# A change to a kernel

A Trainium2 kernel in Tile. Each change is traced through the code before it is run; then its result is given, and at the end why.

## The inputs

From the reference program:

~~~python
kernel_name = 'mk_perceiver_d4_seqx_r4_c9b012'
~~~

The reference program's inputs, by name, type and shape:

~~~text
x: float32 [32, 32, 256]
ctx_768: float32 [32, 257, 192]
L0_xattn_Wq: float32 [256, 256]
L0_xattn_bq: float32 [256]
L0_xattn_Wk: float32 [192, 256]
L0_xattn_bk: float32 [256]
L0_xattn_Wv: float32 [192, 256]
L0_xattn_bv: float32 [256]
L0_xattn_Wo: float32 [256, 256]
L0_xattn_bo: float32 [256]
L0_attn_Wq: float32 [256, 256]
L0_attn_Wk: float32 [256, 256]
L0_attn_Wv: float32 [256, 256]
L0_attn_Wo: float32 [256, 256]
L0_attn_Wqp: float32 [256, 256]
L0_attn_Wkp: float32 [256, 256]
L0_attn_lambda_raw: float32 [16]
L0_ffn_gate_w: float32 [256, 8]
L0_ffn_gate_b: float32 [8]
L0_ffn_w1: float32 [8, 256, 1024]
L0_ffn_b1: float32 [8, 1024]
L0_ffn_w2: float32 [8, 1024, 256]
L0_ffn_b2: float32 [8, 256]
L1_xattn_Wq: float32 [256, 256]
L1_xattn_bq: float32 [256]
L1_xattn_Wk: float32 [192, 256]
L1_xattn_bk: float32 [256]
L1_xattn_Wv: float32 [192, 256]
L1_xattn_bv: float32 [256]
L1_xattn_Wo: float32 [256, 256]
L1_xattn_bo: float32 [256]
L1_attn_w_qkv: float32 [256, 768]
L1_attn_w_out: float32 [256, 256]
L1_attn_b_out: float32 [256]
L1_attn_gamma: float32 [256]
L1_attn_beta: float32 [256]
L1_ffn_gate: float32 [256, 16]
L1_ffn_W1: float32 [16, 256, 512]
L1_ffn_b1: float32 [16, 512]
L1_ffn_W2: float32 [16, 512, 256]
L1_ffn_b2: float32 [16, 256]
L2_xattn_Wq: float32 [256, 512]
L2_xattn_Wk: float32 [192, 512]
L2_xattn_Wv: float32 [192, 512]
L2_xattn_Wo: float32 [512, 256]
L2_xattn_bo: float32 [256]
L2_attn_attention_mask: int32 [4, 512]
L2_attn_ln_attn_g: float32 [256]
L2_attn_ln_attn_b: float32 [256]
L2_attn_Wq: float32 [256, 256]
L2_attn_bq: float32 [256]
L2_attn_Wk: float32 [256, 256]
L2_attn_bk: float32 [256]
L2_attn_Wv: float32 [256, 256]
L2_attn_bv: float32 [256]
L2_attn_ln_conv_g: float32 [256]
L2_attn_ln_conv_b: float32 [256]
L2_attn_conv_w: float32 [256, 64, 4]
L2_attn_conv_b: float32 [256]
L2_attn_ln_boom_g: float32 [256]
L2_attn_ln_boom_b: float32 [256]
L2_attn_Wb: float32 [1024, 256]
L2_attn_bb: float32 [1024]
L2_attn_Wu: float32 [256, 1024]
L2_attn_bu: float32 [256]
L2_ffn_Wr: float32 [256, 8]
L2_ffn_br: float32 [8]
L2_ffn_W1: float32 [8, 256, 256]
L2_ffn_b1: float32 [8, 256]
L2_ffn_W2: float32 [8, 256, 256]
L2_ffn_b2: float32 [8, 256]
L3_xattn_Wq: float32 [256, 256]
L3_xattn_bq: float32 [256]
L3_xattn_Wk: float32 [192, 256]
L3_xattn_bk: float32 [256]
L3_xattn_Wv: float32 [192, 256]
L3_xattn_bv: float32 [256]
L3_attn_Wq: float32 [256, 16, 16]
L3_attn_Wk: float32 [256, 16, 16]
L3_attn_Wv: float32 [256, 16, 16]
L3_attn_Wout: float32 [16, 16, 256]
L3_ffn_qw: float32 [256, 256]
L3_ffn_qb: float32 [256]
L3_ffn_kw: float32 [256, 64]
L3_ffn_kb: float32 [64]
L3_ffn_vw: float32 [256, 64]
L3_ffn_vb: float32 [64]
L3_ffn_ow: float32 [256, 256]
L3_ffn_ob: float32 [256]
L3_ffn_gate_w: float32 [256, 8]
L3_ffn_w1: float32 [8, 256, 512]
L3_ffn_w2: float32 [8, 512, 256]
L3_ffn_norm1_w: float32 [256]
L3_ffn_norm2_w: float32 [256]
~~~

## The kernel

This version passes the check below. Parts that the changes do not touch are left out, as marked.

~~~python
from contextlib import ExitStack
import concourse.bass as bass
import concourse.tile as tile
from concourse import mybir
from concourse.masks import make_identity
from concourse._compat import with_exitstack
F32 = mybir.dt.float32
U32 = mybir.dt.uint32
AF = mybir.ActivationFunctionType
ALU = mybir.AluOpType
AX = mybir.AxisListType
PSUM = bass.MemoryType.PSUM
P = 128
B, S, D = 32, 32, 256
NT = B * S // P
NH = 2
HT = NT // NH
DC = 192
LK = 257
CH = ((0, 86), (86, 86), (172, 85))
CAPACITY = int(1.25 * (B * S) * 2 / 8)
MOST_ROWS = 16 * 384
EPS = 1e-5
CONST_COLS = {"hm16": 8, "hm64": 2, "bd16": 128, "causal": 32, "tri": 128, "stri": 128, "grp": 128, "cnt": 1, "tie8": 64, "tie16": 256}
COLS = [
# ... lines 26 to 31 left out
def _offsets(sizes):
    at, out = 0, {}
    for name, n in sizes:
        out[name] = slice(at, at + n)
        at += n
    return out, at
CONST_AT, N_CONST = _offsets(CONST_COLS.items())
COL_AT, N_COLS = _offsets(COLS)
class Kernel:
    def __init__(self, ctx, tc, a):
        self.tc, self.nc, self.a = tc, tc.nc, a
        self.n = 0
        self.flip = 0
        pool = lambda name, **k: ctx.enter_context(tc.tile_pool(name=name, **k))
        self.const = pool("const", bufs=1)
        self.wts = pool("wts", bufs=2)
        self.act = pool("act", bufs=2)
        self.small = pool("small", bufs=4)
        self.ps_m = pool("ps_m", bufs=2, space=PSUM)
        self.ps_s = pool("ps_s", bufs=2, space=PSUM)
        self.ps_t = pool("ps_t", bufs=2, space=PSUM)
# ... lines 53 to 55 left out
    def t(self, pool, shape, tag, bufs=None):
        self.n += 1
        kw = {} if bufs is None else {"bufs": bufs}
        return pool.tile(list(shape), F32, tag=tag, name=f"{tag}_{self.n}", **kw)
    def tu(self, pool, shape, tag, bufs=None):
        self.n += 1
        return pool.tile(list(shape), U32, tag=tag, name=f"{tag}_{self.n}", bufs=bufs)
    def mm_ps(self):
        return self.t(self.ps_m, [P, 512], "mm")
    def sc_ps(self):
        return self.t(self.ps_s, [P, 2, 512], "sc")
    def tp_ps(self):
        return self.t(self.ps_t, [P, 512], "tp")
    def mm(self, out, lhsT, rhs, start=True, stop=True):
        self.nc.tensor.matmul(out, lhsT, rhs, start=start, stop=stop)
    def copy(self, out, in_):
        self.flip ^= 1
        if self.flip:
            self.nc.vector.tensor_copy(out, in_)
        else:
            self.nc.scalar.copy(out, in_)
    def col(self, name, i):
        s = COL_AT[name].start + i
        return self.cols[:, s : s + 1]
    def cst(self, name):
        return self.consts[:, CONST_AT[name]]
    def load_w(self, ap, tag="w", bufs=8):
        k, n = ap.shape
        w = self.t(self.wts, [P, k // P, n], tag, bufs)
        self.nc.sync.dma_start(w, ap.rearrange("(c p) n -> p c n", p=P))
        return w
    def load_wc(self, ap, tag="w", bufs=8):
        n = ap.shape[1]
        w = self.t(self.wts, [P, 2, n], tag, bufs)
        self.nc.sync.dma_start(w[:, 0, :], ap[0:P, :])
        self.nc.sync.dma_start(w[0:64, 1, :], ap[P:DC, :])
        self.nc.sync.dma_start(w[64:P, 1, :], ap[P:DC, :])
        return w
    def load_row(self, name):
        ap = self.a[name]
        n = ap.shape[-1]
        w = self.t(self.wts, [P, n], "row", 6)
        self.nc.sync.dma_start(w, ap.partition_broadcast(P))
        return w
    def rsqrt(self, var, n, eps, scale=1.0):
        nc = self.nc
        a = self.t(self.small, [P, n], "rs_a")
# ... lines 103 to 112 left out
    def setup(self):
        nc, a = self.nc, self.a
        self.ident = self.t(self.const, [P, P], "ident")
# ... lines 116 to 121 left out
        for i in range(NT):
            xi = self.t(self.const, [P, D], f"x{i}")
            nc.sync.dma_start(xi, a["x"][i * P : (i + 1) * P, :])
            self.x.append(xi)
        self.consts = self.t(self.const, [P, N_CONST], "consts")
        nc.scalar.dma_start(self.consts, a["consts"])
        self.seq = self.t(self.const, [P, 16], "seq")
        nc.vector.reduce_sum(self.seq, self.cst("tie16").rearrange("p (e o) -> p e o", o=16), axis=AX.X)
        self.cols = self.t(self.const, [P, N_COLS], "cols")
        nc.scalar.dma_start(self.cols, a["cols"])
    def clear_places(self):
        z = self.t(self.act, [P, D], "h", 4)
        self.nc.gpsimd.memset(z, 0.0)
        for i in range(MOST_ROWS // (8 * P)):
            self.nc.sync.dma_start(self.xg[i * 8 * P : (i + 1) * 8 * P, :].rearrange("(p j) d -> p j d", j=8), z.unsqueeze(1).to_broadcast([P, 8, D]))
    def load_ctx(self):
        nc, a = self.nc, self.a
        self.ctxA = self.t(self.const, [P, B * LK], "ctxA")
        self.ctxB = self.t(self.const, [P, B // 2 * LK], "ctxB")
        n = 4 * LK
        for g in range(8):
            s = slice(g * n, (g + 1) * n)
            nc.scalar.dma_start(self.ctxA[:, s], a["ctxT"][0:P, s])
            r = slice(64 * (g // 4), 64 * (g // 4) + 64)
            sb = slice(g % 4 * n, (g % 4 + 1) * n)
            nc.scalar.dma_start(self.ctxB[r, sb], a["ctxT"][P:DC, s])
    def transpose_tile(self, src, dst, c0, gb=None):
        nc = self.nc
        tp = self.tp_ps()
        for c in range(2):
            nc.tensor.transpose(tp[:, c * P : (c + 1) * P], src[:, c * P : (c + 1) * P], self.ident)
        if gb is None:
            self.copy(dst[:, :, c0 : c0 + P], tp[:, 0:256].rearrange("p (c t) -> p c t", c=2))
        else:
            for c in range(2):
                nc.vector.tensor_scalar(
                    dst[:, c, c0 : c0 + P], tp[:, c * P : (c + 1) * P], self.col(gb[0], c), self.col(gb[1], c), ALU.mult, ALU.add
                )
    def norm(self, src, dst=None):
        nc = self.nc
        mv = self.t(self.small, [P, HT, 2], "mv")
        for i in range(HT):
            st = self.t(self.small, [P, 6], "st")
            nc.vector.bn_stats(st, src[i])
            nc.vector.bn_aggr(mv[:, i, :], st)
        rstd = self.rsqrt(mv[:, :, 1], HT, EPS)
        out = []
        for i in range(HT):
            h = dst[i] if dst else self.t(self.act, [P, D], "h", 4)
            nc.vector.tensor_scalar(h, src[i], mv[:, i, 0:1], rstd[:, i : i + 1], ALU.subtract, ALU.mult)
            out.append(h)
        return out
    def norm_T(self, src, dst=None, gb=None):
        halves = []
        for hf in range(NH):
            hT = self.t(self.act, [P, 2, 512], "hT", 3)
            s = slice(hf * HT, (hf + 1) * HT)
            for i, h in enumerate(self.norm(src[s], dst[s] if dst else None)):
                self.transpose_tile(h, hT, i * P, gb)
            halves.append(hT)
        return halves
    def project_T(self, dst, hT, w, nc_out, bias=None, func=AF.Identity):
        for f in range(nc_out):
            ps = self.mm_ps()
            for c in range(2):
                self.mm(ps, w[:, c, f * P : (f + 1) * P], hT[:, c, :], c == 0, c == 1)
            if bias is None and func is AF.Identity:
                self.copy(dst[:, f, :], ps)
            elif bias is None:
                self.nc.scalar.activation(dst[:, f, :], ps, func)
            else:
                self.nc.scalar.activation(dst[:, f, :], ps, func, bias=self.col(bias, f))
    def project_out(self, aT, w, n_in):
        ps = self.mm_ps()
        for c in range(n_in):
            self.mm(ps[:, 0:D], aT(c), w[:, c, :], c == 0, c == n_in - 1)
        return ps[:, 0:D]
    def add_row(self, row):
        for i in range(NT):
            self.nc.gpsimd.tensor_tensor(self.x[i], self.x[i], row, ALU.add)
    def kv_keys(self, b):
        r = slice(64 * (b // 16), 64 * (b // 16) + 64)
        return (slice(b * LK, (b + 1) * LK), r, slice(b % 16 * LK, (b % 16 + 1) * LK))
    def keys_T(self, b, w, nf, bias, pool):
        s, r, sb = self.kv_keys(b)
        kt = self.t(pool, [P, nf, LK], "kt", 2)
        for f in range(nf):
            ps = self.mm_ps()
            fs = slice(f * P, (f + 1) * P)
            self.mm(ps[:, 0:LK], w[:, 0, fs], self.ctxA[:, s], True, False)
            self.mm(ps[:, 0:LK], w[r, 1, fs], self.ctxB[r, sb], False, True)
            if bias is not None:
                self.nc.scalar.activation(kt[:, f, :], ps[:, 0:LK], AF.Identity, bias=self.col(bias, f))
            else:
                self.copy(kt[:, f, :], ps[:, 0:LK])
        return kt
    def values(self, b, w, n, row, v):
        nc = self.nc
        s, r, sb = self.kv_keys(b)
        for j, (k0, kn) in enumerate(CH):
            ps = self.mm_ps()
            self.mm(ps[0:kn, 0:n], self.ctxA[:, s.start + k0 : s.start + k0 + kn], w[:, 0, :], True, False)
            self.mm(ps[0:kn, 0:n], self.ctxB[r, sb.start + k0 : sb.start + k0 + kn], w[r, 1, :], False, True)
            if row is not None:
                nc.vector.tensor_tensor(v[0:kn, j, :], ps[0:kn, 0:n], row[0:kn, :], ALU.add)
            else:
                self.copy(v[0:kn, j, :], ps[0:kn, 0:n])
    def zeroed(self, pool, shape, tag):
        out = []
        for i in range(2):
            z = self.t(pool, shape, f"{tag}{i}", 1)
            self.nc.gpsimd.memset(z, 0.0)
            out.append(z)
        return out
    def softmax_row(self, src, p, g, scale, mx, sm):
        self.nc.scalar.activation(p[:, g, :], src, AF.Exp, bias=mx[:, g : g + 1], scale=scale, accum_out=sm[:, g : g + 1])
    def probs_T(self, p, ng, pT):
        for j, (k0, kn) in enumerate(CH):
            tp = self.tp_ps()
            for g in range(ng):
                self.nc.tensor.transpose(tp[0:kn, g * P : (g + 1) * P], p[:, g, k0 : k0 + kn], self.ident)
            self.copy(pT[0:kn, j, :], tp[0:kn, 0 : ng * P])
    def xattn_heads(self, L, heads, clip=None):
        nc, a, tc = self.nc, self.a, self.tc
        hd = 16 if heads == 16 else 64
        nf = heads * hd // P
        hpc = P // hd
        ng = heads * S // P
        scale = heads ** -0.5 if hd == 16 else hd ** -0.5
        mask = self.cst("hm16" if hd == 16 else "hm64")
        biased = hd == 16
        pre = f"L{L}_xattn_"
        one, two = (("w", 8), ("w", 8)) if nf == 2 else (("e1", 2), ("e2", 2))
        wq = self.load_w(a[pre + "Wq"], *one)
        wk = self.load_wc(a[pre + "Wk"], *one)
        wv = self.load_wc(a[pre + "Wv"], *two)
        wo = self.load_w(a[pre + "Wo"], *two)
        bo = self.load_row(pre + "bo")
        bv = self.load_row(pre + "bv") if biased else None
        with ExitStack() as st:
            wk_ = st.enter_context(tc.tile_pool(name=f"xa{L}", bufs=2))
# ... lines 263 to 271 left out
            guard = self.nan_guard(pre, wv, wk_) if clip else None
            def front(b):
                hf, c0 = b // 16, b % 16 * S
                qb = self.t(wk_, [P, nf, hpc, S], "qb", 2)
                nc.gpsimd.tensor_tensor(
                    qb,
                    qT[hf][:, :, c0 : c0 + S].unsqueeze(2).to_broadcast([P, nf, hpc, S]),
                    mask.unsqueeze(1).unsqueeze(3).to_broadcast([P, nf, hpc, S]),
                    ALU.mult,
                )
                kt = self.keys_T(b, wk, nf, pre + "bk" if biased else None, wk_)
                self.values(b, wv, nf * P, bv, vz[b % 2])
                p = self.t(wk_, [P, ng, LK], "p", 2)
                mx = self.t(self.small, [P, 4], "mx")
                sm = self.t(self.small, [P, 4], "sm")
                for gp in range(ng // 2):
                    sc = self.sc_ps()
                    for g2 in range(2):
                        g = 2 * gp + g2
                        if hd == 16:
                            self.mm(sc[:, g2, 0:LK], qb[:, g // 2, g % 2 * 4 : g % 2 * 4 + 4, :], kt[:, g // 2, :])
                        else:
                            for h2 in range(2):
                                self.mm(sc[64 * h2 : 64 * h2 + 64, g2, 0:LK], qb[:, 2 * g + h2, :, :], kt[:, 2 * g + h2, :])
                    gs = slice(2 * gp, 2 * gp + 2)
                    src = sc[:, :, 0:LK]
                    if clip:
                        src = guard["clip"](b, gp, src, clip / scale)
                    nc.vector.reduce_max(mx[:, gs], src, axis=AX.X)
                    nc.vector.tensor_scalar(mx[:, gs], mx[:, gs], -scale, None, ALU.mult)
                    for g2 in range(2):
                        self.softmax_row(src[:, g2, :], p, 2 * gp + g2, scale, mx, sm)
                rs = self.t(self.small, [P, 4], "rs")
                nc.vector.reciprocal(rs[:, 0:ng], sm[:, 0:ng])
                for g in range(ng):
                    nc.vector.tensor_scalar(p[:, g, :], p[:, g, :], rs[:, g : g + 1], None, ALU.mult)
                return p
            def back(b, p):
                hf, c0 = b // 16, b % 16 * S
                v, pT = vz[b % 2], pz[b % 2]
                self.probs_T(p, ng, pT)
                n = hpc * S
                ps = self.mm_ps()
                for f in range(nf):
                    for j in range(3):
                        self.mm(ps[:, f * n : (f + 1) * n], v[:, j, f * P : (f + 1) * P], pT[:, j, f * n : (f + 1) * n], j == 0, j == 2)
                own = self.t(wk_, [P, nf, hpc, S], "own", 2)
                nc.vector.tensor_tensor(
                    own,
                    ps[:, 0 : nf * n].rearrange("p (f h q) -> p f h q", f=nf, h=hpc),
                    mask.unsqueeze(1).unsqueeze(3).to_broadcast([P, nf, hpc, S]),
                    ALU.mult,
                )
                nc.vector.tensor_reduce(qT[hf][:, :, c0 : c0 + S], own.rearrange("p f h q -> p f q h"), AX.X, ALU.add)
            def project(hf):
                for i in range(HT):
                    ps = self.project_out(lambda c: qT[hf][:, c, i * P : (i + 1) * P], wo, nf)
                    xi = self.x[hf * HT + i]
                    nc.vector.tensor_tensor(xi, ps, xi, ALU.add)
            before = None
            for b in range(B):
                p = front(b)
                if before is not None:
                    back(b - 1, before)
                    if b == B // 2 and not guard:
                        project(0)
                before = p
            back(B - 1, before)
            if guard:
                guard["end"](qT)
                project(0)
            project(1)
    def nan_guard(self, pre, wv, pool):
        nc = self.nc
        count = self.t(pool, [P, B * 2], "count", 1)
        meanA = self.t(pool, [P, B], "meanA", 1)
        nc.vector.tensor_reduce(meanA, self.ctxA.rearrange("p (b k) -> p b k", k=LK), AX.X, ALU.add)
        meanB = self.t(pool, [P, B // 2], "meanB", 1)
        nc.vector.tensor_reduce(meanB, self.ctxB.rearrange("p (b k) -> p b k", k=LK), AX.X, ALU.add)
        vmean = self.t(pool, [P, 2, B], "vmean", 1)
        for f in range(2):
            fs = slice(f * P, (f + 1) * P)
            ps = self.sc_ps()
            for hf in range(NH):
                bs, r = slice(hf * 16, hf * 16 + 16), slice(hf * 64, hf * 64 + 64)
                self.mm(ps[:, hf, 0:16], wv[:, 0, fs], meanA[:, bs], True, False)
                self.mm(ps[:, hf, 0:16], wv[r, 1, fs], meanB[r, :], False, True)
                nc.scalar.activation(vmean[:, f, bs], ps[:, hf, 0:16], AF.Identity, bias=self.col(pre + "bv_", f), scale=1.0 / LK)
        def clip(b, gp, src, most):
            junk = self.t(pool, [P, 2, LK], "junk", 1)
            nc.vector.tensor_scalar(junk, src, float("inf"), 0.0, ALU.is_le, ALU.add, accum_out=count[:, 2 * b + gp : 2 * b + gp + 1])
            held = self.t(pool, [P, 2, LK], "held", 2)
            nc.vector.tensor_scalar(held, src, most, -most, ALU.min, ALU.max)
            return held
        def end(aT):
            row = self.t(self.small, [P, 1], "row_n")
            nc.vector.reduce_sum(row, count, axis=AX.X)
            ps = self.mm_ps()
            self.mm(ps[:, 0:1], self.ones, row)
            bad = self.t(self.small, [P, 1], "bad")
            nc.vector.tensor_scalar(bad, ps[:, 0:1], float(B * 16 * S * LK) - 0.5, None, ALU.is_lt)
            for hf in range(NH):
                for f in range(2):
                    nc.vector.copy_predicated(
                        aT[hf][:, f, :].rearrange("p (b q) -> p b q", q=S),
                        bad.bitcast(U32).unsqueeze(2).to_broadcast([P, 16, S]),
                        vmean[:, f, hf * 16 : hf * 16 + 16].unsqueeze(2).to_broadcast([P, 16, S]),
                    )
        return {"clip": clip, "end": end}
    def xattn_one(self):
        nc, a, tc = self.nc, self.a, self.tc
        pre = "L3_xattn_"
        wq, wk, wv = self.load_w(a[pre + "Wq"]), self.load_wc(a[pre + "Wk"]), self.load_wc(a[pre + "Wv"])
        bv = self.load_row(pre + "bv")
        scale = D ** -0.5
        with ExitStack() as st:
            wk_ = st.enter_context(tc.tile_pool(name="xa3", bufs=2))
            vz = [z for n in range(4) for z in self.zeroed(wk_, [P, 3, D], f"v{n}")]
            pz = self.zeroed(wk_, [P, 3, P], "pT")
            hT = self.norm_T(self.x)
            qT = []
            for hf in range(NH):
                q = self.t(wk_, [P, 2, 512], "qT", 2)
                self.project_T(q, hT[hf], wq, 2, pre + "bq")
                qT.append(q)
            def front(i):
                sc = self.sc_ps()
                for b4 in range(4):
                    b = 4 * i + b4
                    kt = self.keys_T(b, wk, 2, pre + "bk", wk_)
                    self.values(b, wv, D, bv, vz[b % 8])
                    c0 = b % 16 * S
                    for f in range(2):
                        self.mm(sc[b4 * S : b4 * S + S, 0, 0:LK], qT[b // 16][:, f, c0 : c0 + S], kt[:, f, :], f == 0, f == 1)
                p = self.t(wk_, [P, 1, LK], "p", 2)
                mx = self.t(self.small, [P, 4], "mx")
                sm = self.t(self.small, [P, 4], "sm")
                nc.vector.reduce_max(mx[:, 0:1], sc[:, 0, 0:LK], axis=AX.X)
                nc.vector.tensor_scalar(mx[:, 0:1], mx[:, 0:1], -scale, None, ALU.mult)
                self.softmax_row(sc[:, 0, 0:LK], p, 0, scale, mx, sm)
                rs = self.t(self.small, [P, 4], "rs")
                nc.vector.reciprocal(rs[:, 0:1], sm[:, 0:1])
                return p, rs
            def back(i, p, rs):
                pT = pz[i % 2]
                self.probs_T(p, 1, pT)
                ps = self.mm_ps()
                for j in range(3):
                    for b4 in range(4):
                        s = slice(b4 * S, b4 * S + S)
                        self.mm(ps[s, 0:D], pT[:, j, s], vz[(4 * i + b4) % 8][:, j, :], j == 0, j == 2)
                nc.vector.scalar_tensor_tensor(self.x[i], ps[:, 0:D], rs[:, 0:1], self.x[i], ALU.mult, ALU.add)
            before = None
            for i in range(NT):
                got = front(i)
                if before is not None:
                    back(i - 1, *before)
                before = got
            back(NT - 1, *before)
    def self_attn(self, pool, hf, parts, hT, wv, bv, soften, wo, end):
        nc = self.nc
        mask = self.cst("hm16").unsqueeze(1).unsqueeze(3).to_broadcast([P, 4, 8, S])
        n = 0
        for i in range(HT):
            ts = slice(i * P, (i + 1) * P)
            v = self.t(pool, [P, D], "sv", 2)
            ps = self.mm_ps()
            for c in range(2):
                self.mm(ps[:, 0:D], hT[:, c, ts], wv[:, c, :], c == 0, c == 1)
            if bv is None:
                self.copy(v, ps[:, 0:D])
            else:
                nc.vector.tensor_tensor(v, ps[:, 0:D], bv, ALU.add)
            sT = self.mm_ps()
            for f in range(2):
# ... lines 447 to 473 left out
            end(hf * HT + i, self.project_out(lambda c: oT[:, c, :], wo, 2))
    def soft_max(self, scale, causal):
        nc = self.nc
        mask = self.cst("causal").unsqueeze(1).to_broadcast([P, 16, S])
        def soften(sc):
            if causal:
                nc.vector.scalar_tensor_tensor(sc, sc, scale, mask, ALU.mult, ALU.add)
            by = 1.0 if causal else scale
            r = self.t(self.small, [P, 16], "sm_r")
            nc.vector.reduce_max(r, sc, axis=AX.X)
            nc.vector.tensor_tensor(sc, sc, r.unsqueeze(2).to_broadcast([P, 16, S]), ALU.subtract)
            nc.scalar.activation(sc, sc, AF.Exp, scale=by)
            nc.vector.reduce_sum(r, sc, axis=AX.X)
            nc.vector.reciprocal(r, r)
            nc.gpsimd.tensor_tensor(sc, sc, r.unsqueeze(2).to_broadcast([P, 16, S]), ALU.mult)
        return soften
    def relu_kernel(self, scale):
        nc = self.nc
        def soften(sc):
            nc.vector.tensor_scalar(sc, sc, 0.0, scale, ALU.max, ALU.mult)
            r = self.t(self.small, [P, 16], "sm_r")
            nc.vector.reduce_sum(r, sc, axis=AX.X)
            nc.vector.tensor_scalar(r, r, 1e-6, None, ALU.add)
            nc.vector.reciprocal(r, r)
            nc.gpsimd.tensor_tensor(sc, sc, r.unsqueeze(2).to_broadcast([P, 16, S]), ALU.mult)
        return soften
    def onto_x(self, i, ps):
        self.nc.vector.tensor_tensor(self.x[i], ps, self.x[i], ALU.add)
    def l0_attn(self):
        nc, a, tc = self.nc, self.a, self.tc
        w = {n: self.load_w(a["L0_attn_" + n]) for n in ("Wq", "Wqp", "Wk", "Wkp", "Wv", "Wo")}
        hT = self.norm_T(self.x)
# ... lines 506 to 508 left out
        with ExitStack() as st:
            pool = st.enter_context(tc.tile_pool(name="sa0", bufs=1))
            W = [P, 2, 512]
            def phases(hf, wt, wp, by, which):
                t = self.t(pool, W, which + "t", 1)
                self.project_T(t, hT[hf], wt, 2)
# ... lines 515 to 547 left out
    def rsqrt_wide(self, pool, ps):
        nc = self.nc
        m = self.t(pool, [P, 512], "rw_m", 1)
        nc.vector.tensor_scalar(m, ps, 1.0 / 16, 1e-6, ALU.mult, ALU.add)
        r = self.t(pool, [P, 512], "rw_r", 2)
        nc.scalar.activation(r, m, AF.Sqrt)
        nc.vector.reciprocal(r, r)
        u = self.t(pool, [P, 512], "rw_u", 1)
        nc.gpsimd.tensor_tensor(u, r, r, ALU.mult)
        nc.vector.scalar_tensor_tensor(u, u, -0.5, m, ALU.mult, ALU.mult)
        nc.vector.scalar_tensor_tensor(r, u, 1.5, r, ALU.add, ALU.mult)
        return r
    def qk_attn(self, pre, names, hT, bq, bk, bv, soften, end):
        a, tc = self.a, self.tc
        w = [self.load_w(a[pre + n]) for n in names]
        with ExitStack() as st:
            pool = st.enter_context(tc.tile_pool(name="sa" + pre, bufs=2))
            for hf in range(NH):
                q = self.t(pool, [P, 2, 512], "q", 2)
                self.project_T(q, hT[hf], w[0], 2, bq)
                k = self.t(pool, [P, 2, 512], "k", 2)
                self.project_T(k, hT[hf], w[1], 2, bk)
                self.self_attn(pool, hf, [(q, k)], hT[hf], w[2], bv, soften, w[3], end)
    def l3_attn(self):
        self.qk_attn("L3_attn_", ("Wq", "Wk", "Wv", "Wout"), self.norm_T(self.x), None, None, None, self.soft_max(0.25, True), self.onto_x)
    def l1_attn(self):
        nc, tc = self.nc, self.tc
        gamma, beta, bo = (self.load_row("L1_attn_" + n) for n in ("gamma", "beta", "b_out"))
        with ExitStack() as st:
            pool = st.enter_context(tc.tile_pool(name="l1a", bufs=1))
            y = [self.t(pool, [P, D], f"y{i}", 1) for i in range(NT)]
            hT = self.norm_T(self.x, y)
            for i in range(NT):
                nc.gpsimd.tensor_tensor(y[i], y[i], bo, ALU.add)
            def end(i, ps):
                nc.vector.tensor_tensor(y[i], ps, y[i], ALU.add)
            self.qk_attn("L1_attn_", ("Wq", "Wk", "Wv", "w_out"), hT, None, None, None, self.relu_kernel(0.25), end)
            for hf in range(NH):
                s = slice(hf * HT, (hf + 1) * HT)
                for yi, xi in zip(self.norm(y[s], y[s]), self.x[s]):
                    nc.gpsimd.tensor_tensor(yi, yi, gamma, ALU.mult)
                    nc.vector.tensor_tensor(yi, yi, beta, ALU.add)
                    nc.vector.tensor_tensor(xi, xi, yi, ALU.add)
    def gates(self, hT, w, E, row=None):
        nc = self.nc
        lg = self.t(self.small, [P, NT, E], "lg", 1)
        for hf in range(NH):
# ... lines 595 to 605 left out
    def top(self, pool, lg, E, k):
        nc = self.nc
        W = [P, NT, E, E]
# ... lines 609 to 617 left out
        before = self.t(self.small, [P, NT, E], "top_n", 1)
        nc.vector.reduce_sum(before, gt, axis=AX.X)
        m = self.t(self.small, [P, NT, E], "top_m", 1)
        nc.vector.tensor_scalar(m, before, k - 0.5, None, ALU.is_lt)
        self.before = before
        return m
    def weights_of(self, lg, m, E, floor=None):
        nc = self.nc
        W = [P, NT, E]
        r = self.t(self.small, [P, NT], "wo_r", 1)
        nc.vector.reduce_max(r, lg, axis=AX.X)
# ... lines 629 to 636 left out
        nc.vector.reduce_sum(r, e, axis=AX.X)
# ... lines 638 to 642 left out
    def moe(self, pool, hT, E, H, w1, w2, b1, func, comb, acc, b2=None):
# ... lines 644 to 656 left out
        def second(e, hf, hid, w):
            for i in range(HT):
                ps = self.mm_ps()
                for m in range(nm):
                    self.mm(ps[:, 0:D], hid[:, m, i * P : (i + 1) * P], w[:, m, :], m == 0, m == nm - 1)
                t = hf * HT + i
                nc.vector.scalar_tensor_tensor(acc[t], ps[:, 0:D], comb[:, t, e : e + 1], acc[t], ALU.mult, ALU.add)
        before = None
# ... lines 665 to 680 left out
    def ranks(self, m, E):
        nc = self.nc
        W = [P, NT, E]
        flat = lambda v: v.rearrange("p t e -> p (t e)")
        ps = self.mm_ps()
# ... lines 686 to 695 left out
    def places(self, pool, rank, comb, E, K, cap):
        nc = self.nc
        W, WK = [P, NT, E], [P, NT, K, E]
        seq = self.seq
        eid = seq[:, 0:E].unsqueeze(1).to_broadcast(W)
        held = self.t(pool, W, "pl_held", 1)
        nc.vector.tensor_scalar(held, rank, cap - 1.0, None, ALU.min)
        at = self.t(pool, W, "pl_at", 1)
# ... lines 704 to 729 left out
        to, of, by = self.places(pool, rank, comb, E, K, cap)
        rows = E * cap
# ... lines 732 to 773 left out
        before = None
# ... lines 775 to 818 left out
    def rest(self, hT, E, H, cap, w1, w2, b1, func, rank, total, comb, acc, b2):
        nc, tc = self.nc, self.tc
        late = self.t(self.small, [P, NT, E], "late", 1)
        nc.vector.scalar_tensor_tensor(late, rank, cap - 0.5, comb, ALU.is_gt, ALU.mult)
        top = self.t(self.small, [P, 1], "most", 1)
        nc.vector.reduce_max(top, total, axis=AX.X)
        flag = self.tu(self.small, [P, 1], "flag", 1)
        nc.vector.tensor_scalar(flag, top, cap + 0.5, None, ALU.is_gt)
        more = nc.values_load(flag[0:1, 0:1], min_val=0, max_val=1, skip_runtime_bounds_check_because="a comparison's result")
        with tc.If(more > 0), tc.tile_pool(name=f"rest{self.n}", bufs=1) as pool:
            self.moe(pool, hT, E, H, w1, w2, b1, func, late, acc, b2)
    def apart(self, group, ins):
        ins = getattr(ins, "ins", ins)
        self.tc.declare_no_dep(ins, group=group, reason="different rows")
        self.tc.add_to_no_dep_group(group, ins)
    def l0_ffn(self):
        a = self.a
        with ExitStack() as st:
            pool = st.enter_context(self.tc.tile_pool(name="f0", bufs=1))
# ... lines 838 to 847 left out
    def l1_ffn(self):
        a = self.a
        with ExitStack() as st:
            pool = st.enter_context(self.tc.tile_pool(name="f1", bufs=1))
            gw = self.load_w(a["L1_ffn_gate"], "gw", 1)
            h = [self.t(pool, [P, D], f"h{i}", 1) for i in range(NT)]
            hT = self.norm_T(self.x, h)
            lg = self.gates(hT, gw, 16)
            m = self.top(pool, lg, 16, 3)
            comb = self.weights_of(lg, m, 16, 1e-12)
            net = (a["L1_ffn_W1"], a["L1_ffn_W2"], "L1_ffn_b1", AF.Relu)
            counts = self.moe_rows(pool, h, 16, 512, 3, 384, *net, m, comb, self.x, a["L1_ffn_b2"])
        self.rest(hT, 16, 512, 384, *net, *counts, comb, self.x, a["L1_ffn_b2"])
    def l2_ffn(self):
        nc, a = self.nc, self.a
        with ExitStack() as st:
            pool = st.enter_context(self.tc.tile_pool(name="f2", bufs=1))
            gw = self.load_w(a["L2_ffn_Wr"], "gw", 1)
            gb = self.load_row("L2_ffn_br")
            hT = self.norm_T(self.x)
            lg = self.gates(hT, gw, 8, gb)
            m = self.top(pool, lg, 8, 2)
            ps = self.mm_ps()
            self.mm(ps[:, 0 : NT * 8], self.cst("grp"), m.rearrange("p t e -> p (t e)"))
            comb = self.t(self.small, [P, NT, 8], "wo_e", 1)
            nc.vector.tensor_scalar(comb, ps[:, 0 : NT * 8].rearrange("p (t e) -> p t e", e=8), 0.5, None, ALU.mult)
            self.moe(pool, hT, 8, 256, a["L2_ffn_W1"], a["L2_ffn_W2"], "L2_ffn_b1", AF.Gelu, comb, self.x, a["L2_ffn_b2"])
    def l2_attn(self):
        nc, a, tc = self.nc, self.a, self.tc
        pre = "L2_attn_"
        wq, wk, wv = (self.load_w(a[pre + n]) for n in ("Wq", "Wk", "Wv"))
        rows = {n: self.load_row(pre + n) for n in ("conv_b", "bq", "bk", "bv", "bu")}
# ... lines 880 to 882 left out
        with ExitStack() as st:
            pool = st.enter_context(tc.tile_pool(name="l2a", bufs=1))
# ... lines 885 to 949 left out
    def rms_half(self, tiles, row):
        nc = self.nc
        ss = self.t(self.small, [P, HT], "rms_s")
        for i, s in enumerate(tiles):
            sq = self.t(self.act, [P, D], "h", 4)
            nc.scalar.activation(sq, s, AF.Square, accum_out=ss[:, i : i + 1])
        r = self.rsqrt(ss, HT, 1e-6, 1.0 / D)
        for i, s in enumerate(tiles):
            nc.vector.scalar_tensor_tensor(s, s, r[:, i : i + 1], row, ALU.mult, ALU.mult)
    def l3_ffn(self):
        nc, a, tc = self.nc, self.a, self.tc
        pre = "L3_ffn_"
        vb, ob, n1, n2 = (self.load_row(pre + n) for n in ("vb", "ob", "norm1_w", "norm2_w"))
        gw = self.load_w(a[pre + "gate_w"], "gw", 1)
        with ExitStack() as st:
            pool = st.enter_context(tc.tile_pool(name="f3", bufs=1))
# ... lines 966 to 969 left out
            def end(i, ps):
                nc.vector.tensor_tensor(src[i], ps, src[i], ALU.add)
# ... lines 972 to 980 left out
            pool = st.enter_context(tc.tile_pool(name="f3m", bufs=1))
            W = [P, NT, 8]
# ... lines 983 to 990 left out
            nc.vector.tensor_scalar(r, r, 1e-6, None, ALU.add)
            nc.vector.reciprocal(r, r)
            nc.vector.tensor_tensor(comb, comb, r.unsqueeze(2).to_broadcast(W), ALU.mult)
            self.moe_rows(pool, src, 8, 512, 2, CAPACITY, a[pre + "w1"], a[pre + "w2"], None, AF.Gelu, m, comb, src)
            for hf in range(NH):
                half = src[hf * HT : (hf + 1) * HT]
                self.rms_half(half, n2)
                for s, x in zip(half, self.x[hf * HT : (hf + 1) * HT]):
                    nc.gpsimd.tensor_tensor(x, x, s, ALU.add)
@with_exitstack
def tile_perceiver(ctx: ExitStack, tc: tile.TileContext, a: dict, out: bass.AP):
    k = Kernel(ctx, tc, a)
    k.setup()
    k.load_ctx()
    k.clear_places()
    k.xattn_heads(0, 16)
    k.l0_attn()
    k.l0_ffn()
    k.xattn_heads(1, 16, clip=1e4)
    k.l1_attn()
    k.l1_ffn()
    k.xattn_heads(2, 8)
    k.l2_attn()
    k.l2_ffn()
    k.xattn_one()
    k.l3_attn()
    k.l3_ffn()
    for i in range(NT):
        tc.nc.sync.dma_start(out[i * P : (i + 1) * P, :], k.x[i])
def _constants():
    import numpy as np
    p = np.arange(P)
    e8, e16 = np.arange(8), np.arange(16)
    same = p[:, None] // S == p[None, :] // S
# ... lines 1025 to 1060 left out
def kernel(**inputs):
    import concourse.bacc as bacc
    from concourse.bass_utils import run_bass_kernel_spmd
    arrays = _layout(inputs)
    nc = bacc.Bacc("TRN2", target_bir_lowering=False, num_devices=1)
    a = {k: nc.dram_tensor(f"in_{k}", v.shape, mybir.dt.from_np(v.dtype), kind="ExternalInput").ap() for k, v in arrays.items()}
    out = nc.dram_tensor("out", (B * S, D), F32, kind="ExternalOutput").ap()
    with tile.TileContext(nc) as tc:
        tile_perceiver(tc, a, out)
    r = run_bass_kernel_spmd(nc, [{f"in_{k}": v for k, v in arrays.items()}], core_ids=[0])
    return r.results[0]["out"].reshape(B, S, D)
~~~

## The check

Each version is built for the chip and then run in the instruction-level simulator with its race detector on. The run must end, and the outputs must be finite and agree with the reference within bounds. A version can fail by a data race, a semaphore race, a deadlock, NaN or inf, wrong values, a read of memory that it has not written, or a refusal by the build. The simulator fills memory that was never written with NaN and refuses most reads of bytes that still belong to an earlier tile. Tile gives a tile its slot at its first write; tiles of one tag take their slots in the order in which the code first writes them, while other ready work may be reordered; a deadlock over slots is found when the kernel is built.

## Change 1, to the kernel above

~~~diff
--- before.py
+++ after.py
@@ -142,9 +142,24 @@
         for g in range(8):
             s = slice(g * n, (g + 1) * n)
             nc.scalar.dma_start(self.ctxA[:, s], a["ctxT"][0:P, s])
-            r = slice(64 * (g // 4), 64 * (g // 4) + 64)
-            sb = slice(g % 4 * n, (g % 4 + 1) * n)
-            nc.scalar.dma_start(self.ctxB[r, sb], a["ctxT"][P:DC, s])
+            rest = a["ctxT"][P:DC, s].rearrange("p (i o k) -> p o i k", o=2, k=LK)
+            for odd in range(2):
+                nc.scalar.dma_start(
+                    self.ctxB[64 * odd : 64 * odd + 64, g * 2 * LK : (g + 1) * 2 * LK].rearrange("p (i k) -> p i k", k=LK), rest[:, odd]
+                )
+    def relate_ctx(self):
+        nc = self.nc
+        self.lastA = self.t(self.const, [P, B], "lastA")
+        self.lastB = self.t(self.const, [P, B // 2], "lastB")
+        self.lastB64 = self.t(self.const, [64, B], "lastB64")
+        for ctx, last, n in ((self.ctxA, self.lastA, 4), (self.ctxB, self.lastB, 2)):
+            v = ctx.rearrange("p (b k) -> p b k", k=LK)
+            nc.vector.tensor_copy(last.unsqueeze(2), v[:, :, LK - 1 : LK])
+            for g in range(8):
+                s = slice(g * n, (g + 1) * n)
+                nc.vector.tensor_tensor(v[:, s, :], v[:, s, :], last[:, s].unsqueeze(2).to_broadcast([P, n, LK]), ALU.subtract)
+        for odd in range(2):
+            nc.sync.dma_start(self.lastB64.rearrange("p (i o) -> p o i", o=2)[:, odd], self.lastB[64 * odd : 64 * odd + 64, :])
     def transpose_tile(self, src, dst, c0, gb=None):
         nc = self.nc
         tp = self.tp_ps()
@@ -200,8 +215,8 @@
         for i in range(NT):
             self.nc.gpsimd.tensor_tensor(self.x[i], self.x[i], row, ALU.add)
     def kv_keys(self, b):
-        r = slice(64 * (b // 16), 64 * (b // 16) + 64)
-        return (slice(b * LK, (b + 1) * LK), r, slice(b % 16 * LK, (b % 16 + 1) * LK))
+        r = slice(64 * (b % 2), 64 * (b % 2) + 64)
+        return (slice(b * LK, (b + 1) * LK), r, slice(b // 2 * LK, (b // 2 + 1) * LK))
     def keys_T(self, b, w, nf, bias, pool):
         s, r, sb = self.kv_keys(b)
         kt = self.t(pool, [P, nf, LK], "kt", 2)
@@ -352,11 +367,12 @@
         for f in range(2):
             fs = slice(f * P, (f + 1) * P)
             ps = self.sc_ps()
-            for hf in range(NH):
-                bs, r = slice(hf * 16, hf * 16 + 16), slice(hf * 64, hf * 64 + 64)
-                self.mm(ps[:, hf, 0:16], wv[:, 0, fs], meanA[:, bs], True, False)
-                self.mm(ps[:, hf, 0:16], wv[r, 1, fs], meanB[r, :], False, True)
-                nc.scalar.activation(vmean[:, f, bs], ps[:, hf, 0:16], AF.Identity, bias=self.col(pre + "bv_", f), scale=1.0 / LK)
+            for odd in range(2):
+                r = slice(odd * 64, odd * 64 + 64)
+                every = lambda v: v.rearrange("p (i o) -> p o i", o=2)[:, odd]
+                self.mm(ps[:, odd, 0:16], wv[:, 0, fs], every(meanA), True, False)
+                self.mm(ps[:, odd, 0:16], wv[r, 1, fs], meanB[r, :], False, True)
+                nc.scalar.activation(every(vmean[:, f, :]), ps[:, odd, 0:16], AF.Identity, bias=self.col(pre + "bv_", f), scale=1.0 / LK)
         def clip(b, gp, src, most):
             junk = self.t(pool, [P, 2, LK], "junk", 1)
             nc.vector.tensor_scalar(junk, src, float("inf"), 0.0, ALU.is_le, ALU.add, accum_out=count[:, 2 * b + gp : 2 * b + gp + 1])
@@ -378,49 +394,254 @@
                         vmean[:, f, hf * 16 : hf * 16 + 16].unsqueeze(2).to_broadcast([P, 16, S]),
                     )
         return {"clip": clip, "end": end}
+    def turned(self, pool, wk, nf, tag):
+        w = self.t(pool, [P, nf, DC], tag, 1)
+        for f in range(nf):
+            fs = slice(f * P, (f + 1) * P)
+            tp = self.tp_ps()
+            self.nc.tensor.transpose(tp[:, 0:P], wk[:, 0, fs], self.ident)
+            self.nc.tensor.transpose(tp[:, P:DC], wk[0:64, 1, fs], self.ident[0:64, 0:64])
+            self.copy(w[:, f, :], tp[:, 0:DC])
+        return w
+    def keys_rows(self, pool, i):
+        nc = self.nc
+        rows = self.t(pool, [P, 2, 2, DC], "rows", 2)
+        tp = self.tp_ps()
+        for o in range(2):
+            for j in range(2):
+                k0 = (2 * i + o) * LK + j * P
+                nc.tensor.transpose(tp[:, (2 * o + j) * P : (2 * o + j + 1) * P], self.ctxA[:, k0 : k0 + P], self.ident)
+        self.copy(rows[:, :, :, 0:P], tp.rearrange("p (o j d) -> p o j d", o=2, j=2))
+        tp = self.tp_ps()
+        for j in range(2):
+            k0 = i * LK + j * P
+            nc.tensor.transpose(tp[:, j * P : (j + 1) * P], self.ctxB[:, k0 : k0 + P], self.ident)
+        self.copy(rows[:, :, :, P:DC], tp[:, 0:256].rearrange("p (j o d) -> p o j d", j=2, o=2))
+        return rows
+    def shifted(self, out, in_, by):
+        self.flip ^= 1
+        if self.flip:
+            self.nc.vector.tensor_scalar(out, in_, by, None, ALU.add)
+        else:
+            self.nc.scalar.activation(out, in_, AF.Identity, bias=by)
+    def xattn_turned(self):
+        nc, a, tc = self.nc, self.a, self.tc
+        pre = "L2_xattn_"
+        scale = 64 ** -0.5
+        NQ, BQ, TQ = 4, 8, 256
+        wq = self.load_w(a[pre + "Wq"], "e1", 2)
+        wk = self.load_wc(a[pre + "Wk"], "e1", 2)
+        wv = self.load_wc(a[pre + "Wv"], "e2", 2)
+        wo = self.load_w(a[pre + "Wo"], "e2", 2)
+        bo = self.load_row(pre + "bo")
+        with ExitStack() as st:
+            pool = st.enter_context(tc.tile_pool(name="xa2", bufs=2))
+            wkT = self.turned(pool, wk, 4, "wkT")
+            hT = self.norm_T(self.x)
+            self.add_row(bo)
+            def queries(n):
+                q = self.t(pool, [P, 4, TQ], "q", 1)
+                ts = slice(n % 2 * TQ, n % 2 * TQ + TQ)
+                for f in range(4):
+                    if f % 2 == 0:
+                        ps = self.mm_ps()
+                    for c in range(2):
+                        self.mm(ps[:, f % 2 * TQ : f % 2 * TQ + TQ], wq[:, c, f * P : (f + 1) * P], hT[n // 2][:, c, ts], c == 0, c == 1)
+                    if f % 2 == 1:
+                        self.copy(q[:, f - 1 : f + 1, :], ps.rearrange("p (f t) -> p f t", f=2))
+                uA = self.t(pool, [P, BQ, 8, S], "uA", 2)
+                uB = self.t(pool, [P, BQ // 2, 8, S], "uB", 2)
+                for f in range(4):
+                    ps = self.sc_ps()
+                    heads = [slice(64 * e, 64 * e + 64) for e in range(2)]
+                    for e, es in enumerate(heads):
+                        self.mm(ps[:, e, 0:TQ], wkT[es, f, 0:P], q[es, f, :])
+                    for o in range(2):
+                        for e, es in enumerate(heads):
+                            qs = q[es, f, :].rearrange("p (i o s) -> p o i s", o=2, s=S)[:, o]
+                            self.mm(ps[64 * o : 64 * o + 64, e, TQ : TQ + P], wkT[es, f, P:DC], qs)
+                    hs = slice(2 * f, 2 * f + 2)
+                    self.copy(uA[:, :, hs, :].rearrange("p b e s -> p e b s"), ps[:, :, 0:TQ].rearrange("p e (b s) -> p e b s", s=S))
+                    self.copy(uB[:, :, hs, :].rearrange("p b e s -> p e b s"), ps[:, :, TQ : TQ + P].rearrange("p e (b s) -> p e b s", s=S))
+                return uA, uB
+            def front(n, i, uA, uB):
+                b0 = n * BQ + 2 * i
+                scs = [self.sc_ps(), self.sc_ps()]
+                for g in range(2):
+                    gs = slice(4 * g, 4 * g + 4)
+                    for o, sc in enumerate(scs):
+                        self.mm(sc[:, g, 0:LK], uA[:, 2 * i + o, gs, :], self.ctxA[:, (b0 + o) * LK : (b0 + o + 1) * LK], True, False)
+                    for o, sc in enumerate(scs):
+                        r = slice(64 * o, 64 * o + 64)
+                        self.mm(sc[:, g, 0:LK], uB[r, i, gs, :], self.ctxB[r, b0 // 2 * LK : (b0 // 2 + 1) * LK], False, True)
+                out = []
+                for sc in scs:
+                    p = self.t(pool, [P, 2, LK], "p", 4)
+                    mx = self.t(self.small, [P, 2], "mx")
+                    sm = self.t(self.small, [P, 2], "sm")
+                    nc.vector.reduce_max(mx, sc[:, :, 0:LK], axis=AX.X)
+                    nc.vector.tensor_scalar(mx, mx, -scale, None, ALU.mult)
+                    for g in range(2):
+                        self.softmax_row(sc[:, g, 0:LK], p, g, scale, mx, sm)
+                    nc.vector.reciprocal(sm, sm)
+                    for g in range(2):
+                        nc.vector.tensor_scalar(p[:, g, 0:256], p[:, g, 0:256], sm[:, g : g + 1], None, ALU.mult)
+                    out.append(p)
+                return out
+            def back(n, i, uA, uB, ps_):
+                b0 = n * BQ + 2 * i
+                rows = self.keys_rows(pool, b0 // 2)
+                pTs = []
+                for p in ps_:
+                    tp = self.tp_ps()
+                    for j in range(2):
+                        for g in range(2):
+                            nc.tensor.transpose(tp[:, (2 * j + g) * P : (2 * j + g + 1) * P], p[:, g, j * P : (j + 1) * P], self.ident)
+                    pT = self.t(pool, [P, 2, 256], "pT", 2)
+                    self.copy(pT, tp.rearrange("p (j t) -> p j t", j=2))
+                    pTs.append(pT)
+                ps = self.mm_ps()
+                for o, pT in enumerate(pTs):
+                    for j in range(2):
+                        self.mm(ps[:, o * 256 : o * 256 + 256], rows[:, o, j, 0:P], pT[:, j, :], j == 0, j == 1)
+                psB = self.mm_ps()
+                for j in range(2):
+                    for o, pT in enumerate(pTs):
+                        self.mm(psB[64 * o : 64 * o + 64, 0:256], rows[:, o, j, P:DC], pT[:, j, :], j == 0, j == 1)
+                flat = lambda v: v.rearrange("p h s -> p (h s)")
+                for o in range(2):
+                    self.shifted(flat(uA[:, 2 * i + o]), ps[:, o * 256 : o * 256 + 256], self.lastA[:, b0 + o : b0 + o + 1])
+                self.shifted(flat(uB[:, i]), psB[:, 0:256], self.lastB[:, b0 // 2 : b0 // 2 + 1])
+            def values(n, uA, uB):
+                ps = self.sc_ps()
+                for f in range(4):
+                    for o in range(2):
+                        r = slice(64 * o, 64 * o + 64)
+                        for e in range(2):
+                            h = 2 * f + e
+                            out = ps[64 * e : 64 * e + 64, o, f * P : (f + 1) * P]
+                            self.mm(out, wv[:, 0, h * 64 : h * 64 + 64], uA.rearrange("p (i o) h s -> p o i h s", o=2)[:, o, :, h, :], True, False)
+                    for o in range(2):
+                        r = slice(64 * o, 64 * o + 64)
+                        for e in range(2):
+                            h = 2 * f + e
+                            out = ps[64 * e : 64 * e + 64, o, f * P : (f + 1) * P]
+                            self.mm(out, wv[r, 1, h * 64 : h * 64 + 64], uB[r, :, h, :], False, True)
+                oT = self.t(pool, [P, 4, TQ], "oT", 1)
+                for o in range(2):
+                    self.copy(
+                        oT.rearrange("p f (i o s) -> p o f i s", o=2, s=S)[:, o], ps[:, o, :].rearrange("p (f i s) -> p f i s", f=4, s=S)
+                    )
+                for t in range(2):
+                    self.onto_x(2 * n + t, self.project_out(lambda c: oT[:, c, t * P : (t + 1) * P], wo, 4))
+            before = None
+            for n in range(NQ):
+                u = queries(n)
+                for i in range(BQ // 2):
+                    p = front(n, i, *u)
+                    if before is not None:
+                        back(*before)
+                        if i == 0:
+                            values(n - 1, *before[2:4])
+                    before = (n, i, *u, p)
+            back(*before)
+            values(NQ - 1, *before[2:4])
     def xattn_one(self):
         nc, a, tc = self.nc, self.a, self.tc
         pre = "L3_xattn_"
         wq, wk, wv = self.load_w(a[pre + "Wq"]), self.load_wc(a[pre + "Wk"]), self.load_wc(a[pre + "Wv"])
         bv = self.load_row(pre + "bv")
         scale = D ** -0.5
+        every = lambda v, o: v.rearrange("p (i o) -> p o i", o=2)[:, o]
         with ExitStack() as st:
-            wk_ = st.enter_context(tc.tile_pool(name="xa3", bufs=2))
-            vz = [z for n in range(4) for z in self.zeroed(wk_, [P, 3, D], f"v{n}")]
-            pz = self.zeroed(wk_, [P, 3, P], "pT")
+            pool = st.enter_context(tc.tile_pool(name="xa3", bufs=2))
+            wkT = self.turned(pool, wk, 2, "wkT")
+            kb = self.t(pool, [P, 2, B], "kb", 1)
+            for f in range(2):
+                fs = slice(f * P, (f + 1) * P)
+                ps = self.sc_ps()
+                for o in range(2):
+                    r = slice(64 * o, 64 * o + 64)
+                    self.mm(ps[:, o, 0:16], wk[:, 0, fs], every(self.lastA, o), True, False)
+                    self.mm(ps[:, o, 0:16], wk[r, 1, fs], self.lastB[r, :], False, True)
+                nc.scalar.activation(kb[:, f, :].rearrange("p (i o) -> p o i", o=2), ps[:, :, 0:16], AF.Identity, bias=self.col(pre + "bk", f))
             hT = self.norm_T(self.x)
-            qT = []
+            self.add_row(bv)
+            uA = self.t(pool, [P, NT * P], "uA", 1)
+            uB = self.t(pool, [P, NT * P], "uB", 1)
+            nc.gpsimd.memset(uB, 0.0)
+            lastS = self.mm_ps()
             for hf in range(NH):
-                q = self.t(wk_, [P, 2, 512], "qT", 2)
+                q = self.t(pool, [P, 2, 512], "q", 2)
                 self.project_T(q, hT[hf], wq, 2, pre + "bq")
-                qT.append(q)
+                ts = slice(hf * 512, hf * 512 + 512)
+                ps = self.sc_ps()
+                for c in range(2):
+                    self.mm(ps[:, 0, :], wkT[:, c, 0:P], q[:, c, :], c == 0, c == 1)
+                for c in range(2):
+                    for o in range(2):
+                        qs = q[:, c, :].rearrange("p (i o s) -> p o i s", o=2, s=S)[:, o]
+                        self.mm(ps[64 * o : 64 * o + 64, 1, 0:256], wkT[:, c, P:DC], qs, c == 0, c == 1)
+                self.copy(uA[:, ts], ps[:, 0, :])
+                for o in range(2):
+                    r = slice(64 * o, 64 * o + 64)
+                    self.copy(uB[r, ts].rearrange("p (i o s) -> p o i s", o=2, s=S)[:, o], ps[r, 1, 0:256].rearrange("p (i s) -> p i s", s=S))
+                for i in range(HT):
+                    for b4 in range(4):
+                        b = hf * 16 + 4 * i + b4
+                        for f in range(2):
+                            self.mm(
+                                lastS[b4 * S : b4 * S + S, hf * HT + i : hf * HT + i + 1],
+                                q[:, f, i * P + b4 * S : i * P + b4 * S + S], kb[:, f, b : b + 1], f == 0, f == 1,
+                            )
+            last = self.t(pool, [P, NT], "last", 1)
+            nc.vector.tensor_copy(last, lastS[:, 0:NT])
             def front(i):
                 sc = self.sc_ps()
-                for b4 in range(4):
-                    b = 4 * i + b4
-                    kt = self.keys_T(b, wk, 2, pre + "bk", wk_)
-                    self.values(b, wv, D, bv, vz[b % 8])
-                    c0 = b % 16 * S
-                    for f in range(2):
-                        self.mm(sc[b4 * S : b4 * S + S, 0, 0:LK], qT[b // 16][:, f, c0 : c0 + S], kt[:, f, :], f == 0, f == 1)
-                p = self.t(wk_, [P, 1, LK], "p", 2)
-                mx = self.t(self.small, [P, 4], "mx")
-                sm = self.t(self.small, [P, 4], "sm")
+                for k in range(2):
+                    for b4 in range(4):
+                        b = 4 * i + b4
+                        u, ctx, c = ((uA, self.ctxA, b), (uB, self.ctxB, b // 2))[k]
+                        self.mm(sc[b4 * S : b4 * S + S, 0, 0:LK], u[:, b * S : b * S + S], ctx[:, c * LK : (c + 1) * LK], k == 0, k == 1)
+                rows = [self.keys_rows(pool, 2 * i + k) for k in range(2)]
+                p = self.t(pool, [P, 1, LK], "p", 2)
+                mx = self.t(self.small, [P, 2], "mx")
+                sm = self.t(self.small, [P, 2], "sm")
+                s = last[:, i : i + 1]
                 nc.vector.reduce_max(mx[:, 0:1], sc[:, 0, 0:LK], axis=AX.X)
-                nc.vector.tensor_scalar(mx[:, 0:1], mx[:, 0:1], -scale, None, ALU.mult)
+                nc.vector.tensor_scalar(mx[:, 0:1], mx[:, 0:1], s, -scale, ALU.add, ALU.mult)
+                nc.vector.scalar_tensor_tensor(mx[:, 0:1], s, scale, mx[:, 0:1], ALU.mult, ALU.add)
                 self.softmax_row(sc[:, 0, 0:LK], p, 0, scale, mx, sm)
-                rs = self.t(self.small, [P, 4], "rs")
-                nc.vector.reciprocal(rs[:, 0:1], sm[:, 0:1])
-                return p, rs
-            def back(i, p, rs):
-                pT = pz[i % 2]
-                self.probs_T(p, 1, pT)
+                nc.vector.reciprocal(sm[:, 0:1], sm[:, 0:1])
+                return p, sm, rows
+            def back(i, p, sm, rows):
+                tp = self.tp_ps()
+                for j in range(2):
+                    nc.tensor.transpose(tp[:, j * P : (j + 1) * P], p[:, 0, j * P : (j + 1) * P], self.ident)
+                pT = self.t(pool, [P, 2, P], "pT", 2)
+                self.copy(pT, tp[:, 0:256].rearrange("p (j t) -> p j t", j=2))
                 ps = self.mm_ps()
-                for j in range(3):
+                for j in range(2):
                     for b4 in range(4):
                         s = slice(b4 * S, b4 * S + S)
-                        self.mm(ps[s, 0:D], pT[:, j, s], vz[(4 * i + b4) % 8][:, j, :], j == 0, j == 2)
-                nc.vector.scalar_tensor_tensor(self.x[i], ps[:, 0:D], rs[:, 0:1], self.x[i], ALU.mult, ALU.add)
+                        self.mm(ps[s, 0:DC], pT[:, j, s], rows[b4 // 2][:, b4 % 2, j, :], j == 0, j == 1)
+                w = self.t(pool, [P, DC], "w", 2)
+                nc.vector.tensor_scalar(w, ps[:, 0:DC], sm[:, 0:1], None, ALU.mult)
+                tp = self.tp_ps()
+                nc.tensor.transpose(tp[:, 0:P], w[:, 0:P], self.ident)
+                nc.tensor.transpose(tp[0:64, P : 2 * P], w[:, P:DC], self.ident)
+                wT = self.t(pool, [P, 2, P], "wT", 2)
+                for c, (n, shift) in enumerate(((P, self.lastA), (64, self.lastB64))):
+                    nc.vector.tensor_tensor(
+                        wT[0:n, c, :].rearrange("p (b s) -> p b s", s=S),
+                        tp[0:n, c * P : (c + 1) * P].rearrange("p (b s) -> p b s", s=S),
+                        shift[0:n, 4 * i : 4 * i + 4].unsqueeze(2).to_broadcast([n, 4, S]),
+                        ALU.add,
+                    )
+                ps = self.mm_ps()
+                self.mm(ps[:, 0:D], wT[:, 0, :], wv[:, 0, :], True, False)
+                self.mm(ps[:, 0:D], wT[0:64, 1, :], wv[0:64, 1, :], False, True)
+                self.onto_x(i, ps[:, 0:D])
             before = None
             for i in range(NT):
                 got = front(i)
@@ -1009,7 +1230,8 @@
     k.xattn_heads(1, 16, clip=1e4)
     k.l1_attn()
     k.l1_ffn()
-    k.xattn_heads(2, 8)
+    k.relate_ctx()
+    k.xattn_turned()
     k.l2_attn()
     k.l2_ffn()
     k.xattn_one()
~~~

### Trace

**Step 1. The diff, in its order.**
- `load_ctx`: `ctxB` now holds even batches on partitions 0-63 and odd batches on 64-127, at slot `b // 2`.
- `relate_ctx`: new const tiles `lastA`, `lastB`, `lastB64`; subtracts key 256 from `ctxA` and `ctxB` in place.
- `kv_keys`: indices follow the new layout.
- `nan_guard`: the `vmean` loop goes by parity, in banks `ps[:, odd]`.
- `turned`: tag `wkT`, one `tp` per `f`.
- `keys_rows`: tag `rows`, 2 slots, two `tp` tiles per call.
- `xattn_turned`: pool `xa2`, tags q, uA, uB, p, pT, oT; PSUM tags mm, sc, tp.
- `xattn_one`: rewritten with `keys_rows` called in `front`, and `lastS` in tag mm.
- The call order gains `relate_ctx` after `l1_ffn`.

**Step 2. Does the new ctxB layout agree with its readers?** For g=0, `rest` is [64, o=2, i=2, 257], holding batches 0,2 and 1,3. Odd batches go to partitions 64-127, columns 0 to 2·257. For g=7, batches 28..31 go to slots 14 and 15. `kv_keys(31)` gives rows 64:128 and slot 15. The sizes agree, and `r = slice(64 * (b % 2), 64 * (b % 2) + 64)` closes it.

**Step 3. nan_guard.** `every(meanA)` selects 16 batches of one parity, and `meanB[r, :]` holds the same 16 batches in slot order. Each parity has its own PSUM bank, so no start flag clears the other group's bits. The output `every(vmean[:, f, :])` puts them back in batch order.

**Step 4. relate_ctx.** `tensor_copy` writes `last` before the subtraction reads it, and `last` is a separate tile, so the column that becomes zero does not destroy the operand. Sixteen `tensor_tensor` instructions cover A (8×4=32 batches) and B (8×2=16). All operands start at partition 0. `lastB64` is filled by two DMAs, parity o into every second column, before `xattn_one` reads it.

In `queries`, `ps[:, e, ...]` keeps row tile e in bank e, and every matmul into it is a complete group. In `values`, for f=0 the two open groups in bank o are on partitions 0-63 and 64-127. The Trainium skill's PSUM page says that groups in different quadrants of a bank are independent. Each group gets its second matmul before f=1 starts in that bank. The clearing suspicion closes there.

**Step 6. xattn_turned slots.** `front` takes both `sc` slots, and releases them by the exponentials into p. Tag p has four slots: two from the previous front, two from this one. At n=1, `queries(1)` takes the second uA while uA of n=0 waits for `back` and `values(0)`; at n=2 `values(0)` is already earlier in the code. `keys_rows` is called inside `back` here, so each `rows` tile is consumed in the same call. No cycle here.

**Step 7. keys_rows: does the second copy match the tile's axes?** `rows` is read as `rows[:, o, j, ...]`. The first copy reads tp columns (2·o+j)·128, axes o then j, which agrees. The ctxB part sits at column j·128 + o·64 + d. Its copy is `self.copy(rows[:, :, :, P:DC], tp[:, 0:256].rearrange("p (j o d) -> p j o d", j=2, o=2))`. The source axes are j, o; the destination axes are o, j. Both are 2, so shapes pass. `rows[:, 0, 1, P:DC]` receives j=0, o=1: the odd batch's first 128 keys instead of the even batch's second 128. `rows[:, 1, 0, P:DC]` receives the even batch's second half. `back` multiplies `rows[:, o, j, P:DC]` by `pT[:, j, :]`, so dims 128..191 of the attended context mix two batches. That would be finite and wrong if the program runs.

**Step 8. lastS in tag mm.** First writes of mm go: two project tiles for hf=0, then `lastS`, then two project tiles for hf=1. `lastS` stays live until `tensor_copy(last, ...)`. Slots come from a free pool, so the other slot serves the hf=1 projections one at a time, each released by its activation. Each column of `lastS` is a finished two-matmul group before another start in its quadrant; a start clears bits, not data. This closes.

**Step 9. xattn_one's rows: are two slots enough across the software pipeline?** The loop runs `got = front(i)` and then `back(i - 1, *before)`. `front` does `rows = [self.keys_rows(pool, 2 * i + k) for k in range(2)]`, two tiles per trip.
- `front(0)` writes R0 and R1, filling both slots.
- `front(1)` calls `keys_rows(pool, 2)`: transposes into T5 and T6 (numbering this method's row tiles T1..T4 for trip 0), each then copied into R2.
- R2 cannot get a slot until R0 or R1 is released. Their readers are `back(0)`'s matmuls, `rows[b4 // 2][:, b4 % 2, j, :]`, which come after `front(1)` in the code.

Could `back(0)` be scheduled ahead? Its matmuls need `pT`, which is copied from `tp = self.tp_ps()`, call it T9.

**Step 10. Can T9 pass?** Tag tp has two slots (`ps_t`, `bufs=2`). First writes of one tag keep the code's order: T5, T6 (for R2), T7, T8 (for R3), T9 (back 0). T5 and T6 take the two slots. They are released only after their copies into R2. T7 needs one of those slots, and T9 follows T7 and T8. The cycle is:
- copy T5 into R2 waits for the release of R0 or R1;
- R0 and R1 wait for `back(0)`'s matmuls;
- those wait for `pT`, hence T9;
- T9 waits behind T7, which waits for T5 or T6 to be released, which waits for the copy into R2.

No other instruction releases a `rows` or a tp slot here. Reordering of other ready work does not help, since every edge is a slot or data edge. The cycle occurs at i=1 on every schedule.

**Step 11. Remaining places.** In `xattn_one`, `mx` becomes (max+s)(−scale)+s·scale, equal to −scale·max. The `sm` tile crosses one trip with four slots. `pT`, `w` and `wT` live within `back`. New const tiles add 128+64+128 bytes per partition; the `xa2` pool is about the size of the old one. Operands of the new vector instructions start at partition 0, and GpSimd touches only SBUF (`memset(uB, 0.0)`).

**Step 12. Forecast.** Two faults were followed to the end: the swapped j/o axes in `keys_rows`, which would give wrong values, and the four `rows` tiles needed against two slots in `xattn_one`, tied by the tp order into a cycle. The slot cycle is met when the kernel is built, before any value exists, so a deadlock is expected first; if it did not arise, wrong values would follow.

Verdict before the run: it deadlocks (chance of passing: 2 in 100).

### Result

The version deadlocked.

~~~text
DeadlockException: Deadlock detected!
Tile e1_4259_19292 (needed by I-19293, InstDMACopy from kernel.py::85) is waiting for a slot of tag 'e1' of pool 'wts' (bufs=2); all of that tag's slots are held by e1_4236_19203, e1_4246_19238.
Tile e2_4260_19294 (needed by I-19295, InstDMACopy from kernel.py::85) is waiting for a slot of tag 'e2' of pool 'wts' (bufs=2); all of that tag's slots are held by e2_4237_19205, e2_4247_19240.
Tile w_4057_18076 (needed by I-18077, InstDMACopy from kernel.py::85) is waiting for a slot of tag 'w' of pool 'wts' (bufs=8); all of that tag's slots are held by w_3657_16165, w_3885_17025, w_3886_17027, w_3887_17029, w_3888_17031, w_4054_18070, w_4055_18072, w_4056_18074.
Tile rows_3724_16456 (needed by I-16462, InstTensorCopy from kernel.py::74) is waiting for a slot of tag 'rows' of pool 'xa3' (bufs=2); all of that tag's slots are held by rows_3714_16417, rows_3717_16428.
Tile tp_3728_16468 (needed by I-16469, InstMatmult from kernel.py::413) is waiting for a slot of tag 'tp' of pool 'ps_t' (bufs=2); all of that tag's slots are held by tp_3725_16457, tp_3726_16463.
Tile p_3747_16543 (needed by I-16549, InstActivation from kernel.py::252) is waiting for a slot of tag 'p' of pool 'xa3' (bufs=2); all of that tag's slots are held by p_3720_16439, p_3730_16478.
Tile sc_3774_16642 (needed by I-16643, InstMatmult from kernel.py::70) is waiting for a slot of tag 'sc' of pool 'ps_s' (bufs=2); all of that tag's slots are held by sc_3740_16512, sc_3757_16577.
If the tiles on a line above must be live at the same time, raise bufs= for their tag or give some of them another tag.
  line 1290, in kernel: with tile.TileContext(nc) as tc:
~~~

## Trying a fix

Steps 9 and 10 found it: rows_3724 is the third `rows` tile, held off by rows_3714 and rows_3717, while tp_3728 waits on tp_3725 and tp_3726. Building `rows` inside `back` needs only two slots. The line quoted in step 7 orders its axes o, j: its pattern is `p (j o d) -> p o j d`.

~~~diff
--- before.py
+++ after.py
@@ -604,5 +604,4 @@
                         u, ctx, c = ((uA, self.ctxA, b), (uB, self.ctxB, b // 2))[k]
                         self.mm(sc[b4 * S : b4 * S + S, 0, 0:LK], u[:, b * S : b * S + S], ctx[:, c * LK : (c + 1) * LK], k == 0, k == 1)
-                rows = [self.keys_rows(pool, 2 * i + k) for k in range(2)]
                 p = self.t(pool, [P, 1, LK], "p", 2)
                 mx = self.t(self.small, [P, 2], "mx")
@@ -614,6 +613,7 @@
                 self.softmax_row(sc[:, 0, 0:LK], p, 0, scale, mx, sm)
                 nc.vector.reciprocal(sm[:, 0:1], sm[:, 0:1])
-                return p, sm, rows
-            def back(i, p, sm, rows):
+                return p, sm
+            def back(i, p, sm):
+                rows = [self.keys_rows(pool, 2 * i + k) for k in range(2)]
                 tp = self.tp_ps()
                 for j in range(2):
~~~

Each `back` now writes and reads its own two `rows` tiles, so the next pair waits only for matmuls whose `tp` tiles come earlier in the code. The pipeline still carries `p` and `sm`, within their slots, and no tile is added. The remaining risk is a second fault that the deadlock hid: wrong values, should `keys_rows` order its axes wrongly after all, or a race in the rewritten layers. Chance of passing: 80 in 100.

The patched version passed the check.

The run confirms that moving the `keys_rows` calls into `back` removes the cycle and that no second fault was hidden for the check; it was not run on a chip. The patch cures the fault: each pair of `rows` tiles is written and read in one call. It gives up making those tiles one trip ahead, in `front`. Raising the `"rows"` count in `keys_rows` from 2 to 4 would also cover the four tiles that are live across two trips; `keys_rows` serves both pools, so both `xa2` and `xa3` would need the room.

## Why change 1 failed

Steps 9 and 10 had the cause right. The rule, given with the check, is that tiles of one tag are first written in code order, so a late stage cannot overtake a blocked producer of a tag that both use. Before the change, `front` kept its values in the eight tiles of `vz`, indexed `vz[b % 8]`: four batches a trip over two trips, exactly what the one-trip delay needs.

On a chip. The build stops while the instructions are being ordered, so no program exists and nothing reaches a chip.

The trace in hindsight. The forecast of a deadlock was right, and step 10 decided it.

Step 7 is false on the swapped axes: the `rearrange` in the line it quotes already yields o, j, as the destination has them, and the patched version, which leaves `keys_rows` as it was, passed. Step 12 is therefore false in counting two faults and in "wrong values would follow".

Step 11 is false in "Operands of the new vector instructions start at partition 0": the copies into `uB[r, ts]` start at partition 64 for o=1, and with three copies per half the engine alternates, so one of the two halves puts that copy on Vector. Its claim on the size of the `xa2` pool rested on left-out lines.

To carry over. When a software-pipelined loop moves tile production into the early stage while the readers stay in the late one, count the tiles that are live at once, over as many trips as they stay live, against the tag's slots, and check whether the late stage needs another tag whose first writes queue behind the blocked producer.
